# A change to a kernel

A Trainium2 kernel in Tile for eight cores. Each change is traced through the code before it is run; then its result is given, and at the end why.

## The inputs

From the reference program:

~~~python
kernel_name = 'mk_prb_d1_jaxref_r8_249ffe'
~~~

The reference program's inputs, by name, type and shape, before any split over the cores:

~~~text
L0_attn_u: bfloat16 [2, 2048, 128]
L0_attn_in_proj_w: bfloat16 [642, 128]
L0_attn_conv_w: bfloat16 [384, 1, 4]
L0_attn_conv_b: bfloat16 [384]
L0_attn_dt_bias: bfloat16 [2]
L0_attn_A_log: bfloat16 [2]
L0_attn_D_param: bfloat16 [2]
L0_attn_norm_w: bfloat16 [256]
L0_attn_out_proj_w: bfloat16 [128, 256]
L0_ffn_gate_w: bfloat16 [8, 128]
L0_ffn_w1: bfloat16 [8, 341, 128]
L0_ffn_w2: bfloat16 [8, 341, 128]
L0_ffn_w3: bfloat16 [8, 128, 341]
~~~

## The kernel

This version passes the check below. Lines that stand in the diff are not repeated here, as marked.

~~~python
import numpy as np
import concourse.bass as bass
from concourse import mybir
BF = mybir.dt.bfloat16
F32 = mybir.dt.float32
ACT = mybir.ActivationFunctionType
# ... lines 7 to 13 stand in the diff
        "L0_ffn_w2": (ALL, None, None),
        "L0_ffn_w3": (ALL, None, None),
    }
def core_table():
    t = np.zeros((8, 128, 8), np.float32)
    for r in range(8):
        j = r % 4
        t[r, :, 0] = 1.0 if j > 0 else 0.0
        t[r, :, 1] = 1.0 if j > 0 else 0.0
        t[r, :, 2] = 1.0 if j > 1 else 0.0
        t[r, :, 3] = 1.0 if j > 2 else 0.0
        t[r, :, 4] = 1.0 - t[r, :, 2]
        t[r, :, 5] = 1.0 - t[r, :, 3]
    return t
def kernel(tc, ins, outs):
    nc = tc.nc
    pe, dve, act, pool, sp = nc.tensor, nc.vector, nc.scalar, nc.gpsimd, nc.sync
    u = ins["L0_attn_u"].rearrange("b l d -> (b l) d")
    ins = {k: (v[tuple(slice(None) for _ in v.shape)]) for k, v in ins.items()}
# ... lines 33 to 77 stand in the diff
        wo = sb.tile([128, 256], BF, name="wo")
# ... lines 79 to 90 stand in the diff
        pool.affine_select(out=identf[:], in_=onesf[:], pattern=[[1, 128]], compare_op=ALU.is_equal, fill=0.0, base=0, channel_multiplier=-1)
        upf = sb.tile([128, 128], F32, name="upf")
# ... lines 93 to 100 stand in the diff
            t = sb.tile([128, 4], F32, name="rst")
            dve.tensor_scalar(out=x[:], in0=src, scalar1=eps, scalar2=None, op0=ALU.add)
            dve.tensor_scalar(out=g[:], in0=x[:].bitcast(mybir.dt.int32), scalar1=1, scalar2=None, op0=ALU.logical_shift_right)
            dve.tensor_scalar(out=y[:].bitcast(mybir.dt.int32), in0=g[:], scalar1=-1.0, scalar2=float(0x5F3759DF), op0=ALU.mult, op1=ALU.add)
            for _ in range(3):
# ... lines 106 to 155 stand in the diff
        act.activation(out=rstd[:], in_=mv[:, :, 1], func=ACT.Sqrt, bias=epst[:])
        dve.reciprocal(out=rstd[:], in_=rstd[:])
        dve.tensor_tensor(out=rstd[:, 4:5], in0=rstd[:, 4:5], in1=tab[:, 0:1], op=ALU.mult)
# ... lines 159 to 196 stand in the diff
            ag = rot.tile([128, 4, 128], F32, name="ag", tag="ag", bufs=2)
            dve.tensor_tensor(out=ag[:], in0=prv, in1=cum[:, h, :].unsqueeze(2).broadcast_to([128, 4, 128]), op=ALU.subtract)
# ... lines 199 to 244 stand in the diff
        R = sb.tile([128, 3, 128], F32, name="R")
        pay = sb.tile([128, 130], BF, name="pay")
        dve.tensor_copy(R[:, 0, :], psS[:, 0:128])
        for i in range(1, 4):
            dst = R[:, i, :] if i < 3 else pay[:, 0:128]
            dve.scalar_tensor_tensor(out=dst, in0=R[:, i - 1, :], scalar=Ec[:, i, 127:128], in1=psS[:, i * 128:(i + 1) * 128], op0=ALU.mult, op1=ALU.add)
        pp = sb.tile([128, 3], F32, name="pp")
        dve.tensor_copy(pp[:, 0:1], Ec[:, 0, 127:128])
        for i in range(1, 3):
            dve.tensor_tensor(out=pp[:, i:i + 1], in0=pp[:, i - 1:i], in1=Ec[:, i, 127:128], op=ALU.mult)
        dve.tensor_tensor(out=pay[:, 128:130].bitcast(F32), in0=pp[:, 2:3], in1=Ec[:, 3, 127:128], op=ALU.mult)
        sall = sb.tile([128, 8, 130], BF, name="sall")
# ... lines 257 to 321 stand in the diff
        cf = sb.tile([128, 4], F32, name="cf")
        dve.tensor_scalar(out=cf[:, 3:4], in0=selD[:, 1, :], scalar1=tab[:, 2:3], scalar2=tab[:, 4:5], op0=ALU.mult, op1=ALU.add)
        dve.tensor_scalar(out=cf[:, 2:3], in0=selD[:, 2, :], scalar1=tab[:, 3:4], scalar2=tab[:, 5:6], op0=ALU.mult, op1=ALU.add)
        dve.tensor_scalar(out=cf[:, 1:2], in0=cf[:, 2:3], scalar1=tab[:, 2:3], scalar2=None, op0=ALU.mult)
        dve.tensor_scalar(out=cf[:, 0:1], in0=cf[:, 2:3], scalar1=cf[:, 3:4], scalar2=tab[:, 1:2], op0=ALU.mult, op1=ALU.mult)
        sin = sb.tile([128, 128], F32, name="sin")
        dve.tensor_scalar(out=sin[:], in0=sel[:, 0, 0:128], scalar1=cf[:, 0:1], scalar2=None, op0=ALU.mult)
        dve.scalar_tensor_tensor(out=sin[:], in0=sel[:, 1, 0:128], scalar=cf[:, 1:2], in1=sin[:], op0=ALU.mult, op1=ALU.add)
        dve.scalar_tensor_tensor(out=sin[:], in0=sel[:, 2, 0:128], scalar=tab[:, 3:4], in1=sin[:], op0=ALU.mult, op1=ALU.add)
        stot = sb.tile([128, 4, 128], BF, name="stot")
        dve.tensor_copy(stot[:, 0, :], sin[:])
        for i in range(1, 4):
            dve.scalar_tensor_tensor(out=stot[:, i, :], in0=sin[:], scalar=pp[:, i - 1:i], in1=R[:, i - 1, :], op0=ALU.mult, op1=ALU.add)
# ... lines 335 to 395 stand in the diff
~~~

## The check

Each version is built for the chip and then run in the instruction-level simulator with its race detector on. The run must end, and the outputs must be finite and agree with the reference within bounds. A version can fail by a data race, a semaphore race, a deadlock, NaN or inf, wrong values, a read of memory that it has not written, or a refusal by the build. The simulator fills memory that was never written with NaN and refuses most reads of bytes that still belong to an earlier tile. Tile gives a tile its slot at its first write; tiles of one tag take their slots in the order in which the code first writes them, while other ready work may be reordered; a deadlock over slots is found when the kernel is built.

## Change 1, to the kernel above

~~~diff
--- before.py
+++ after.py
@@ -7,7 +7,7 @@
 ALU = mybir.AluOpType
 ALL = ("core_a", "core_b", "hbm")
 GROUPS = [list(range(8))]
-M3 = (128, 128, 85)
+M3 = (113, 113, 115)
 def input_shard_spec():
     return {
         "L0_ffn_w1": (ALL, None, None),
@@ -33,45 +33,49 @@
     win = ins["L0_attn_in_proj_w"]
     pid = nc.partition_id()
     table = nc.inline_tensor(core_table(), name="core_table")
+    AP = bass.AP
     with (
         tc.sbuf_pool(name="sb", bufs=1) as sb,
         tc.sbuf_pool(name="rot", bufs=3) as rot,
         tc.psum_pool(name="ps", bufs=1) as ps,
+        tc.manual_schedule(engines={mybir.EngineType.Activation}),
     ):
-        def mt(name):
-            return ps.tile([128, 512], F32, name=name, tag="m", bufs=3)
-        def mtb(name):
-            return ps.tile([128, 1024], BF, name=name, tag="m", bufs=3)
-        wn = sb.tile([128, 5, 128], BF, name="wn")
-        act.dma_start(out=wn[:], in_=win[0:640, :].rearrange("(j p) c -> p j c", p=128))
+        def bank(name, tag="m"):
+            return ps.tile([128, 512], F32, name=name, tag=tag, bufs={"m": 3, "h1": 2, "h2": 2, "acc": 1}[tag])
+        def bankb(name, tag="m"):
+            return ps.tile([128, 1024], BF, name=name, tag=tag, bufs={"m": 3, "h1": 2, "h2": 2, "acc": 1}[tag])
+        def bcast_row(ap1d, n):
+            return ap1d.unsqueeze(0).broadcast_to([128, n])
+        alog = sb.tile([128, 2], BF, name="alog")
+        act.dma_start(out=alog[:], in_=bcast_row(ins["L0_attn_A_log"], 2))
+        wx = sb.tile([128, 3, 128], BF, name="wx")
+        act.dma_start(out=wx[:], in_=win[256:640, :].rearrange("(p j) c -> p j c", j=3))
         cw = sb.tile([128, 3, 4], BF, name="cw")
-        act.dma_start(out=cw[:], in_=ins["L0_attn_conv_w"].rearrange("(j p) o k -> p j (o k)", p=128))
-        dg = sb.tile([10, 128], BF, name="dg")
-        act.dma_start(out=dg[0:2, :], in_=win[640:642, :])
-        act.dma_start(out=dg[2:10, :], in_=ins["L0_ffn_gate_w"][:, :])
+        act.dma_start(out=cw[:], in_=ins["L0_attn_conv_w"].rearrange("(p j) o k -> p j (o k)", j=3))
         us = sb.tile([128, 5, 128], BF, name="us")
         pool.memset(us[:, 4, :], 0.0)
-        sp.dma_start(out=us[:, 0:4, :], in_=u[bass.ds(pid * 512, 512), :].rearrange("(i p) c -> p i c", p=128))
+        sp.dma_start(out=us[:, 0:4, :].rearrange("p (h j) c -> p h (j c)", h=2), in_=u[bass.ds(pid * 512, 512), :].rearrange("(h p j) c -> p h (j c)", h=2, j=2))
         sp.dma_start(out=us[0:3, 4, :], in_=u[bass.ds(((pid + 7) % 8) * 512 + 509, 3), :])
         tab = sb.tile([128, 8], F32, name="tab")
         sp.dma_start(out=tab[:], in_=table[bass.ds(pid, 1), :, :].rearrange("o p k -> p (o k)"))
-        w1n = sb.tile([128, 3, 128], BF, name="w1n")
-        w2n = sb.tile([128, 3, 128], BF, name="w2n")
+        dg = sb.tile([10, 128], BF, name="dg")
+        pool.dma_start(out=dg[0:2, :], in_=win[640:642, :])
+        pool.dma_start(out=dg[2:10, :], in_=ins["L0_ffn_gate_w"][:, :])
+        wz = sb.tile([128, 2, 128], BF, name="wz")
+        sp.dma_start(out=wz[:], in_=win[0:256, :].rearrange("(p j) c -> p j c", j=2))
+        w1n = sb.tile([115, 3, 128], BF, name="w1n")
+        w2n = sb.tile([115, 3, 128], BF, name="w2n")
         w3n = sb.tile([128, 341], BF, name="w3n")
         for dst, src in ((w1n, ins["L0_ffn_w1"]), (w2n, ins["L0_ffn_w2"])):
-            act.dma_start(out=dst[:, 0:2, :], in_=src[0, 0:256, :].rearrange("(j p) c -> p j c", p=128))
-            act.dma_start(out=dst[0:85, 2, :], in_=src[0, 256:341, :])
-        act.dma_start(out=w3n[:], in_=ins["L0_ffn_w3"][0, :, :])
-        def bcast_row(ap1d, n):
-            return ap1d.unsqueeze(0).broadcast_to([128, n])
-        alog = sb.tile([128, 2], BF, name="alog")
-        sp.dma_start(out=alog[:], in_=bcast_row(ins["L0_attn_A_log"], 2))
+            win3 = AP(tensor=src.tensor, offset=src.offset, ap=[[128, 115], [113 * 128, 3], [1, 128]])
+            sp.dma_start(out=dst[:], in_=win3)
+        sp.dma_start(out=w3n[:], in_=ins["L0_ffn_w3"][0, :, :])
+        dtb = sb.tile([1, 2], BF, name="dtb")
+        pool.dma_start(out=dtb[:], in_=ins["L0_attn_dt_bias"].unsqueeze(0))
+        cbr = sb.tile([1, 384], BF, name="cbr")
+        pool.dma_start(out=cbr[:], in_=ins["L0_attn_conv_b"].unsqueeze(0))
         dpar = sb.tile([128, 2], BF, name="dpar")
         sp.dma_start(out=dpar[:], in_=bcast_row(ins["L0_attn_D_param"], 2))
-        dtb = sb.tile([1, 2], BF, name="dtb")
-        sp.dma_start(out=dtb[:], in_=ins["L0_attn_dt_bias"].unsqueeze(0))
-        cbr = sb.tile([1, 384], BF, name="cbr")
-        sp.dma_start(out=cbr[:], in_=ins["L0_attn_conv_b"].unsqueeze(0))
         cbc = sb.tile([128, 1], BF, name="cbc")
         for h in range(2):
             sp.dma_start(out=cbc[h * 64:(h + 1) * 64, :], in_=ins["L0_attn_conv_b"][320:384].unsqueeze(1))
@@ -79,12 +83,12 @@
         sp.dma_start(out=wo[:], in_=ins["L0_attn_out_proj_w"][:, :])
         nw = sb.tile([128, 2], BF, name="nw")
         sp.dma_start(out=nw[:], in_=ins["L0_attn_norm_w"].rearrange("(h p) -> p h", p=128))
-        up = sb.tile([128, 4, 128], BF, name="up")
-        sp.dma_start(out=up[:], in_=u[bass.ds(pid * 512, 512), :].rearrange("(p j) c -> p j c", j=4))
+        onesb = sb.tile([128, 512], BF, name="onesb")
+        dve.memset(onesb[:], 1.0)
         onesf = sb.tile([128, 128], F32, name="onesf")
         dve.memset(onesf[:], 1.0)
-        onesb = sb.tile([128, 512], BF, name="onesb")
-        dve.memset(onesb[:], 1.0)
+        epst = sb.tile([128, 1], F32, name="epst")
+        dve.memset(epst[:], 1e-5)
         identb = sb.tile([128, 128], BF, name="identb")
         pool.affine_select(out=identb[:], in_=onesb[:, 0:128], pattern=[[1, 128]], compare_op=ALU.is_equal, fill=0.0, base=0, channel_multiplier=-1)
         identf = sb.tile([128, 128], F32, name="identf")
@@ -93,8 +97,9 @@
         pool.affine_select(out=upf[:], in_=onesf[:], pattern=[[1, 128]], compare_op=ALU.is_ge, fill=0.0, base=0, channel_multiplier=-1)
         iota = sb.tile([128, 8], F32, name="iota")
         pool.iota(iota[:], pattern=[[1, 8]], base=0, channel_multiplier=0, allow_small_or_imprecise_dtypes=True)
-        epst = sb.tile([128, 1], F32, name="epst")
-        dve.memset(epst[:], 1e-5)
+        warm = bank("warm")
+        for _ in range(7):
+            pe.matmul(warm[:], lhsT=onesb[:, 0:128], rhs=onesb[:], start=True, stop=True)
         def rsqrt(y, src, eps):
             x = sb.tile([128, 4], F32, name="rsx")
             g = sb.tile([128, 4], mybir.dt.int32, name="rsg")
@@ -106,50 +111,16 @@
                 dve.tensor_tensor(out=t[:], in0=y[:], in1=y[:], op=ALU.mult)
                 dve.scalar_tensor_tensor(out=t[:], in0=t[:], scalar=-0.5, in1=x[:], op0=ALU.mult, op1=ALU.mult)
                 dve.scalar_tensor_tensor(out=y[:], in0=t[:], scalar=1.5, in1=y[:], op0=ALU.add, op1=ALU.mult)
+        aneg = sb.tile([128, 2], F32, name="aneg")
+        act.activation(out=aneg[:], in_=alog[:], func=ACT.Exp)
+        dve.tensor_scalar(out=aneg[:], in0=aneg[:], scalar1=-1.0, scalar2=None, op0=ALU.mult)
         wk = sb.tile([128, 3, 4, 128], BF, name="wk")
         for j in range(3):
-            for k in range(4):
-                dve.tensor_scalar(out=wk[:, j, k, :], in0=wn[:, 2 + j, :], scalar1=cw[:, j, k:k + 1], scalar2=0.5, op0=ALU.mult, op1=ALU.mult)
-        wT = sb.tile([128, 2, 1024], BF, name="wT")
-        for hf in range(2):
-            pt = mtb("ptw")
-            for kk in range(2):
-                for j in range(3):
-                    o = kk * 384 + j * 128
-                    pe.transpose(pt[:, o:o + 128], wk[:, j, hf * 2 + kk, :], identb[:])
-            if hf == 0:
-                for j in range(2):
-                    pe.transpose(pt[:, 768 + j * 128:896 + j * 128], wn[:, j, :], identb[:])
-                dve.tensor_copy(wT[:, 0, :], pt[:])
-            else:
-                pe.transpose(pt[:, 768:778], dg[:, :], identb[0:10, 0:10])
-                dve.tensor_copy(wT[:, 1, 0:778], pt[:, 0:778])
-        def tap(k, lo, hi):
-            return wT[:, k // 2, (k % 2) * 384 + lo:(k % 2) * 384 + hi]
-        wall = []
-        wsend = []
-        for j in range(3):
-            m = M3[j]
-            ws = sb.tile([128, 2 * m + 128], BF, name=f"ws{j}")
-            pt = mtb("ptf")
-            pe.transpose(pt[:, 0:m], w1n[0:m, j, :], identb[0:m, 0:m])
-            pe.transpose(pt[:, 128:128 + m], w2n[0:m, j, :], identb[0:m, 0:m])
-            pe.transpose(pt[0:m, 256:384], w3n[:, j * 128:j * 128 + m], identb[:])
-            if m < 128:
-                pool.memset(ws[64:128, 2 * m:2 * m + 128], 0.0)
-            src = pt[:, 0:256].rearrange("p (a b) -> p a b", a=2)[:, :, 0:m]
-            dve.tensor_copy(ws[:, 0:2 * m].rearrange("p (a b) -> p a b", a=2), src)
-            act.copy(ws[0:m, 2 * m:2 * m + 128], pt[0:m, 256:384])
-            wsend.append(ws)
-        for j in range(3):
-            wall.append(sb.tile([128, 8, 2 * M3[j] + 128], BF, name=f"wall{j}"))
-        with tc.collective(replica_groups=GROUPS, shared_outs=[w[:] for w in wall], sems=3) as cc:
-            for j in range(3):
-                inc = cc.remote_dma_broadcast_einops(wall[j][:], wsend[j][:], remote_sem=cc.sems[j], repeat="R p f -> S p R f")
-                cc.wait_inc(cc.sems[j], inc, acquire=[wall[j][:]])
+            (pool if j == 2 else dve).tensor_tensor(
+                out=wk[:, j], in0=wx[:, j, :].unsqueeze(1).broadcast_to([128, 4, 128]), in1=cw[:, j, :].unsqueeze(2).broadcast_to([128, 4, 128]), op=ALU.mult)
         st6 = sb.tile([128, 5, 6], F32, name="st6")
         mv = sb.tile([128, 5, 2], F32, name="mv")
-        for i in range(5):
+        for i in (0, 1, 2, 3, 4):
             dve.bn_stats(st6[:, i, :], us[:, i, :])
             dve.bn_aggr(mv[:, i, :], st6[:, i, :])
         rstd = sb.tile([128, 5], F32, name="rstd")
@@ -159,38 +130,73 @@
         xn = sb.tile([128, 5, 128], BF, name="xn")
         for i in (4, 0, 1, 2, 3):
             dve.tensor_scalar(out=xn[:, i, :], in0=us[:, i, :], scalar1=mv[:, i, 0:1], scalar2=rstd[:, i:i + 1], op0=ALU.subtract, op1=ALU.mult)
-        ptu = mtb("ptu")
+        ptu = bankb("ptu")
         for i in range(4):
             pe.transpose(ptu[:, i * 128:(i + 1) * 128], us[:, i, :], identb[:])
+        wT = sb.tile([128, 4, 384], BF, name="wT")
+        wzT = sb.tile([128, 256], BF, name="wzT")
+        dgT = sb.tile([128, 10], BF, name="dgT")
+        ptz = bankb("ptz", "acc")
+        for j in range(2):
+            pe.transpose(ptz[:, j * 128:(j + 1) * 128], wz[:, j, :], identb[:])
+        pe.transpose(ptz[:, 256:266], dg[:, :], identb[0:10, 0:10])
         uT = sb.tile([128, 512], BF, name="uT")
+        act.copy(dgT[:], ptz[:, 256:266])
         act.copy(uT[:], ptu[:, 0:512])
-        ptx = mtb("ptx")
+        act.copy(wzT[:].rearrange("c (p j) -> c j p", j=2), ptz[:, 0:256].rearrange("c (j p) -> c j p", j=2))
+        for hf in range(2):
+            pt = bankb("ptw", "h1")
+            for kk in range(2):
+                for j in range(3):
+                    o = kk * 384 + j * 128
+                    pe.transpose(pt[:, o:o + 128], wk[:, j, hf * 2 + kk, :], identb[:])
+            act.copy(wT[:, hf * 2:hf * 2 + 2, :].rearrange("c k (p j) -> c k j p", j=3), pt[:, 0:768].rearrange("c (k j p) -> c k j p", k=2, j=3))
+        ptx = bankb("ptx")
         pe.transpose(ptx[:, 512:516], xn[0:4, 4, :], identb[0:4, 0:4])
         for i in range(4):
             pe.transpose(ptx[:, i * 128:(i + 1) * 128], xn[:, i, :], identb[:])
-        xT = sb.tile([128, 515], BF, name="xT")
-        act.copy(xT[:, 0:3], ptx[:, 512:515])
-        dve.tensor_copy(xT[:, 3:515], ptx[:, 0:512])
-        pdt = mt("pdt")
+        xT = sb.tile([128, 516], BF, name="xT")
+        dve.tensor_copy(xT[:, 1:4], ptx[:, 512:515])
+        for h in range(2):
+            dve.tensor_copy(xT[:, 4 + h * 256:260 + h * 256].rearrange("c (p j) -> c j p", j=2), ptx[:, h * 256:(h + 1) * 256].rearrange("c (j p) -> c j p", j=2))
+        wall = []
+        wsend = []
+        for j in range(3):
+            m = M3[j]
+            ws = sb.tile([128, 2 * m + 128], BF, name=f"ws{j}")
+            pt = bankb("ptf", "h2")
+            pe.transpose(pt[:, 0:m], w1n[0:m, j, :], identb[0:m, 0:m])
+            pe.transpose(pt[:, 128:128 + m], w2n[0:m, j, :], identb[0:m, 0:m])
+            pe.transpose(pt[0:m, 256:384], w3n[:, j * 113:j * 113 + m], identb[:])
+            pool.memset(ws[96:128, 2 * m:2 * m + 128], 0.0)
+            src = pt[:, 0:256].rearrange("p (a b) -> p a b", a=2)[:, :, 0:m]
+            act.copy(ws[:, 0:2 * m].rearrange("p (a b) -> p a b", a=2), src)
+            act.copy(ws[0:m, 2 * m:2 * m + 128], pt[0:m, 256:384])
+            wsend.append(ws)
+        for j in range(3):
+            wall.append(sb.tile([128, 8, 2 * M3[j] + 128], BF, name=f"wall{j}"))
+        with tc.collective(replica_groups=GROUPS, shared_outs=[w[:] for w in wall], sems=3) as cc:
+            for j in range(3):
+                inc = cc.remote_dma_broadcast_einops(wall[j][:], wsend[j][:], remote_sem=cc.sems[j], repeat="R p f -> S p R f")
+                cc.wait_inc(cc.sems[j], inc, acquire=[wall[j][:]])
+        pdt = bank("pdt")
         pdv = pdt[:, 0:8].rearrange("p (h i) -> p h i", h=2)
         for i in range(4):
-            pe.matmul(pdv[:, :, i], lhsT=xT[:, 3 + i * 128:131 + i * 128], rhs=wT[:, 1, 768:770], start=True, stop=False)
+            pe.matmul(pdv[:, :, i], lhsT=xT[:, 4 + i * 128:132 + i * 128], rhs=dgT[:, 0:2], start=True, stop=False)
             pe.matmul(pdv[:, :, i], lhsT=onesb[0:1, 0:128], rhs=dtb[:], start=False, stop=True)
         dt = sb.tile([128, 2, 4], F32, name="dt")
         act.activation(out=dt[:], in_=pdv, func=ACT.Softplus)
-        aneg = sb.tile([128, 2], F32, name="aneg")
-        act.activation(out=aneg[:], in_=alog[:], func=ACT.Exp)
         dtA = sb.tile([128, 2, 4], F32, name="dtA")
-        for h in range(2):
-            dve.tensor_scalar(out=dtA[:, h, :], in0=dt[:, h, :], scalar1=aneg[:, h:h + 1], scalar2=-1.0, op0=ALU.mult, op1=ALU.mult)
-        pcum = mt("pcum")
+        dve.tensor_tensor(out=dtA[:], in0=dt[:], in1=aneg[:].unsqueeze(2).broadcast_to([128, 2, 4]), op=ALU.mult)
+        pcum = bank("pcum")
         pe.matmul(pcum[:, 0:8], lhsT=upf[:], rhs=dtA[:].rearrange("p h i -> p (h i)"), start=True, stop=True)
         cum = sb.tile([128, 2, 4], F32, name="cum")
         dve.tensor_copy(cum[:], pcum[:, 0:8].rearrange("p (h i) -> p h i", h=2))
         L = sb.tile([128, 2, 4, 128], BF, name="L")
+        Ld = sb.tile([128, 2, 4, 128], BF, name="Ld")
         Ec = sb.tile([128, 4, 128], F32, name="Ec")
         for h in range(2):
-            pr = mt("pr")
+            pr = bank("pr")
             prv = pr[:].rearrange("p (i t) -> p i t", i=4)
             for i in range(4):
                 pe.matmul(prv[:, i, :], lhsT=cum[:, h, i:i + 1].broadcast_to([128, 128]), rhs=identf[:], start=True, stop=True)
@@ -199,46 +205,85 @@
             act.activation(out=Ec[h * 64:(h + 1) * 64], in_=prv[h * 64:(h + 1) * 64], func=ACT.Exp)
             act.activation(out=L[:, h], in_=ag[:], func=ACT.Exp)
             pool.affine_select(out=L[:, h], in_=L[:, h], pattern=[[0, 4], [1, 128]], compare_op=ALU.is_ge, fill=0.0, base=0, channel_multiplier=-1)
+            pool.tensor_tensor(out=Ld[:, h], in0=L[:, h], in1=dt[:, h, :].unsqueeze(2).broadcast_to([128, 4, 128]), op=ALU.mult)
+        pg = bank("pg")
+        pgv = pg[:, 0:32].rearrange("p (i e) -> p i e", i=4)
+        for i in range(4):
+            pe.matmul(pgv[:, i, :], lhsT=uT[:, i * 128:(i + 1) * 128], rhs=dgT[:, 2:10], start=True, stop=True)
+        pe.matmul(pg[:, 32:40], lhsT=onesb[:, 0:128], rhs=dgT[:, 2:10], start=True, stop=True)
+        gs = sb.tile([128, 8], F32, name="gs")
+        dve.tensor_copy(gs[:], pg[:, 32:40])
+        lg = sb.tile([128, 4, 8], F32, name="lg")
+        dve.tensor_tensor(out=lg[:], in0=gs[:].unsqueeze(1).broadcast_to([128, 4, 8]), in1=mv[:, 0:4, 0].unsqueeze(2).broadcast_to([128, 4, 8]), op=ALU.mult)
+        dve.tensor_tensor(out=lg[:], in0=pgv, in1=lg[:], op=ALU.subtract)
+        dve.tensor_tensor(out=lg[:], in0=lg[:], in1=rstd[:, 0:4].unsqueeze(2).broadcast_to([128, 4, 8]), op=ALU.mult)
+        m8 = sb.tile([128, 4, 8], F32, name="m8")
+        ix = sb.tile([128, 4, 8], mybir.dt.uint32, name="ix")
+        for i in range(4):
+            dve.max(out=m8[:, i, :], in_=lg[:, i, :])
+        for i in range(4):
+            dve.max_index(out=ix[:, i, :], in_max=m8[:, i, :], in_values=lg[:, i, :])
+        ed = sb.tile([128, 4], F32, name="ed")
+        dve.tensor_tensor(out=ed[:], in0=m8[:, :, 1], in1=m8[:, :, 0], op=ALU.subtract)
+        act.activation(out=ed[:], in_=ed[:], func=ACT.Exp)
+        ixf = sb.tile([128, 4, 2], F32, name="ixf")
+        dve.tensor_copy(ixf[:], ix[:, :, 0:2])
+        oh = sb.tile([128, 2, 4, 8], F32, name="oh")
+        for k in range(2):
+            dve.tensor_tensor(out=oh[:, k], in0=iota[:].unsqueeze(1).broadcast_to([128, 4, 8]), in1=ixf[:, :, k].unsqueeze(2).broadcast_to([128, 4, 8]), op=ALU.is_equal)
+        tw = sb.tile([128, 2, 4], F32, name="tw")
+        dve.tensor_scalar(out=tw[:, 1], in0=ed[:], scalar1=1.0, scalar2=None, op0=ALU.add)
+        dve.reciprocal(out=tw[:, 0], in_=tw[:, 1])
+        dve.tensor_tensor(out=tw[:, 1], in0=ed[:], in1=tw[:, 0], op=ALU.mult)
+        for k in range(2):
+            dve.tensor_tensor(out=oh[:, k], in0=oh[:, k], in1=tw[:, k].unsqueeze(2).broadcast_to([128, 4, 8]), op=ALU.mult)
+        route = sb.tile([128, 4, 8], BF, name="route")
+        dve.tensor_tensor(out=route[:], in0=oh[:, 0], in1=oh[:, 1], op=ALU.add)
+        ptr = bankb("ptr")
+        for i in range(4):
+            pe.transpose(ptr[0:8, i * 128:(i + 1) * 128], route[:, i, :], identb[:])
+        rT = sb.tile([8, 512], BF, name="rT")
+        for h in range(2):
+            dve.tensor_copy(rT[:, h * 256:(h + 1) * 256].rearrange("c (p j) -> c j p", j=2), ptr[0:8, h * 256:(h + 1) * 256].rearrange("c (j p) -> c j p", j=2))
+        Rb = sb.tile([128, 8, 512], BF, name="Rb")
+        xrT = sb.tile([128, 8, 512], BF, name="xrT")
+        for e in range(8):
+            sp.dma_start(out=Rb[:, e, :], in_=rT[e:e + 1, :].unsqueeze(1).broadcast_to([1, 128, 512]))
+        for e in range(8):
+            dve.tensor_tensor(out=xrT[:, e, :], in0=xT[:, 4:516], in1=Rb[:, e, :], op=ALU.mult)
         xB = sb.tile([128, 4, 320], BF, name="xB")
-        cbh = sb.tile([1, 384], BF, name="cbh")
-        dve.tensor_scalar(out=cbh[:], in0=cbr[:], scalar1=0.5, scalar2=None, op0=ALU.mult)
-        for i in range(4):
-            px = mt("px")
+        for i in range(4):
+            px = bank("px", "h1" if i < 2 else "h2")
             for k in range(4):
-                pe.matmul(px[:, 0:320], lhsT=xT[:, i * 128 + k:i * 128 + k + 128], rhs=tap(k, 0, 320), start=(k == 0), stop=False)
-            pe.matmul(px[:, 0:320], lhsT=onesb[0:1, 0:128], rhs=cbh[:, 0:320], start=False, stop=True)
-            th = rot.tile([128, 320], BF, name="th", tag="th")
-            act.activation(out=th[:], in_=px[:, 0:320], func=ACT.Tanh)
-            dve.scalar_tensor_tensor(out=xB[:, i, :], in0=th[:], scalar=1.0, in1=px[:, 0:320], op0=ALU.add, op1=ALU.mult)
+                pe.matmul(px[:, 0:320], lhsT=xT[:, i * 128 + k + 1:i * 128 + k + 129], rhs=wT[:, k, 0:320], start=(k == 0), stop=False)
+            pe.matmul(px[:, 0:320], lhsT=onesb[0:1, 0:128], rhs=cbr[:, 0:320], start=False, stop=True)
+            act.activation(out=xB[:, i, :], in_=px[:, 0:320], func=ACT.Silu)
         c2w = sb.tile([128, 4, 2, 64], BF, name="c2w")
+        for a in range(2):
+            pool.tensor_copy(c2w[:, :, a, :], wT[:, :, 320:384])
+        pc = bank("pc", "acc")
         for k in range(4):
-            dve.tensor_copy(c2w[:, k], tap(k, 320, 384).unsqueeze(1).broadcast_to([128, 2, 64]))
-        pc = mt("pc")
-        for k in range(4):
-            pe.matmul(pc[:], lhsT=c2w[:, k].rearrange("p a b -> p (a b)"), rhs=xT[:, k:k + 512], start=(k == 0), stop=(k == 3))
-        cbc2 = sb.tile([128, 1], F32, name="cbc2")
-        dve.tensor_scalar(out=cbc2[:], in0=cbc[:], scalar1=0.5, scalar2=None, op0=ALU.mult)
-        thc = sb.tile([128, 512], BF, name="thc")
-        act.activation(out=thc[:], in_=pc[:], func=ACT.Tanh, bias=cbc2[:])
-        cv = sb.tile([128, 512], BF, name="cv")
-        dve.tensor_scalar(out=cv[:], in0=pc[:], scalar1=cbc2[:], scalar2=None, op0=ALU.add)
+            pe.matmul(pc[:], lhsT=c2w[:, k].rearrange("p a b -> p (a b)"), rhs=xT[:, k + 1:k + 513], start=(k == 0), stop=(k == 3))
+        cbf = sb.tile([128, 1], F32, name="cbf")
+        pool.tensor_copy(cbf[:], cbc[:])
         C2 = sb.tile([128, 512], BF, name="C2")
-        dve.scalar_tensor_tensor(out=C2[:], in0=thc[:], scalar=1.0, in1=cv[:], op0=ALU.add, op1=ALU.mult)
+        act.activation(out=C2[:], in_=pc[:], func=ACT.Silu, bias=cbf[:])
         CE = sb.tile([128, 512], BF, name="CE")
-        dve.tensor_tensor(out=CE[:], in0=C2[:], in1=Ec[:].rearrange("p i t -> p (i t)"), op=ALU.mult)
-        ptb = mtb("ptb")
+        pool.tensor_tensor(out=CE[:], in0=C2[:], in1=Ec[:].rearrange("p i t -> p (i t)"), op=ALU.mult)
+        sz = sb.tile([128, 2, 512], BF, name="sz")
+        for h in range(2):
+            pz = bank("pz")
+            pe.matmul(pz[:], lhsT=wzT[:, h * 128:(h + 1) * 128], rhs=xT[:, 4:516], start=True, stop=True)
+            act.activation(out=sz[:, h, :], in_=pz[:], func=ACT.Silu)
+        ptb = bankb("ptb")
         for i in range(4):
             pe.transpose(ptb[0:64, i * 128:(i + 1) * 128], xB[:, i, 256:320], identb[:])
         BT = sb.tile([64, 512], BF, name="BT")
         dve.tensor_copy(BT[:], ptb[0:64, 0:512])
-        w = sb.tile([128, 2, 4], F32, name="w")
-        dve.tensor_tensor(out=w[:], in0=dt[:], in1=L[:, :, :, 127], op=ALU.mult)
         Bw = sb.tile([128, 4, 2, 64], BF, name="Bw")
-        xdt = sb.tile([128, 4, 2, 128], BF, name="xdt")
-        for i in range(4):
-            for h in range(2):
-                dve.tensor_scalar(out=Bw[:, i, h, :], in0=xB[:, i, 256:320], scalar1=w[:, h, i:i + 1], scalar2=None, op0=ALU.mult)
-        psS = mt("psS")
+        for h in range(2):
+            pool.tensor_tensor(out=Bw[:, :, h, :], in0=xB[:, :, 256:320], in1=Ld[:, h, :, 127].unsqueeze(2).broadcast_to([128, 4, 64]), op=ALU.mult)
+        psS = bank("psS")
         for i in range(4):
             for h in range(2):
                 pe.matmul(psS[h * 64:(h + 1) * 64, i * 128:(i + 1) * 128], lhsT=Bw[:, i, h, :], rhs=xB[:, i, h * 128:(h + 1) * 128], start=True, stop=True)
@@ -257,65 +302,15 @@
         with tc.collective(replica_groups=GROUPS, shared_outs=[sall[:]], sems=1) as cc:
             inc = cc.remote_dma_broadcast_einops(sall[:], pay[:], remote_sem=cc.sems[0], repeat="R p f -> S p R f")
             cc.wait_inc(cc.sems[0], inc, acquire=[sall[:]])
-        pg = mt("pg")
-        pgv = pg[:, 0:32].rearrange("p (i e) -> p i e", i=4)
-        for i in range(4):
-            pe.matmul(pgv[:, i, :], lhsT=uT[:, i * 128:(i + 1) * 128], rhs=wT[:, 1, 770:778], start=True, stop=True)
-        pe.matmul(pg[:, 32:40], lhsT=onesb[:, 0:128], rhs=wT[:, 1, 770:778], start=True, stop=True)
-        gs = sb.tile([128, 8], F32, name="gs")
-        dve.tensor_copy(gs[:], pg[:, 32:40])
-        lg = sb.tile([128, 4, 8], F32, name="lg")
-        dve.tensor_tensor(out=lg[:], in0=gs[:].unsqueeze(1).broadcast_to([128, 4, 8]), in1=mv[:, 0:4, 0].unsqueeze(2).broadcast_to([128, 4, 8]), op=ALU.mult)
-        dve.tensor_tensor(out=lg[:], in0=pgv, in1=lg[:], op=ALU.subtract)
-        dve.tensor_tensor(out=lg[:], in0=lg[:], in1=rstd[:, 0:4].unsqueeze(2).broadcast_to([128, 4, 8]), op=ALU.mult)
-        m8 = sb.tile([128, 4, 8], F32, name="m8")
-        ix = sb.tile([128, 4, 8], mybir.dt.uint32, name="ix")
-        for i in range(4):
-            dve.max(out=m8[:, i, :], in_=lg[:, i, :])
-            dve.max_index(out=ix[:, i, :], in_max=m8[:, i, :], in_values=lg[:, i, :])
-        ixf = sb.tile([128, 4, 2], F32, name="ixf")
-        dve.tensor_copy(ixf[:], ix[:, :, 0:2])
-        tw = sb.tile([128, 4, 2], F32, name="tw")
-        ed = sb.tile([128, 4], F32, name="ed")
-        dve.tensor_tensor(out=ed[:], in0=m8[:, :, 1], in1=m8[:, :, 0], op=ALU.subtract)
-        act.activation(out=ed[:], in_=ed[:], func=ACT.Exp)
-        dve.tensor_scalar(out=tw[:, :, 1], in0=ed[:], scalar1=1.0, scalar2=None, op0=ALU.add)
-        dve.reciprocal(out=tw[:, :, 0], in_=tw[:, :, 1])
-        dve.tensor_tensor(out=tw[:, :, 1], in0=ed[:], in1=tw[:, :, 0], op=ALU.mult)
-        oh = sb.tile([128, 4, 2, 8], F32, name="oh")
-        for i in range(4):
-            dve.tensor_tensor(out=oh[:, i], in0=iota[:].unsqueeze(1).broadcast_to([128, 2, 8]), in1=ixf[:, i, :].unsqueeze(2).broadcast_to([128, 2, 8]), op=ALU.is_equal)
-            dve.tensor_tensor(out=oh[:, i], in0=oh[:, i], in1=tw[:, i, :].unsqueeze(2).broadcast_to([128, 2, 8]), op=ALU.mult)
-        route = sb.tile([128, 4, 8], F32, name="route")
-        dve.tensor_tensor(out=route[:], in0=oh[:, :, 0, :], in1=oh[:, :, 1, :], op=ALU.add)
-        xr = sb.tile([128, 4, 8, 128], BF, name="xr")
-        for i in range(4):
-            pool.tensor_tensor(out=xr[:, i], in0=xn[:, i, :].unsqueeze(1).broadcast_to([128, 8, 128]), in1=route[:, i, :].unsqueeze(2).broadcast_to([128, 8, 128]), op=ALU.mult)
-        xrT = []
-        for e2 in range(4):
-            ptr = mtb("ptr")
-            for ee in range(2):
-                for i in range(4):
-                    o = ee * 512 + i * 128
-                    pe.transpose(ptr[:, o:o + 128], xr[:, i, e2 * 2 + ee, :], identb[:])
-            t = sb.tile([128, 2, 512], BF, name=f"xrT{e2}")
-            act.copy(t[:].rearrange("p a b -> p (a b)"), ptr[:])
-            xrT.append(t)
-        pgm = mt("pgm")
+        pgm = bank("pgm")
         for i in range(4):
             pe.matmul(pgm[:, i * 128:(i + 1) * 128], lhsT=BT[:, i * 128:(i + 1) * 128], rhs=C2[0:64, i * 128:(i + 1) * 128], start=True, stop=True)
         DI = sb.tile([128, 2, 128], BF, name="DI")
-        Mt = sb.tile([128, 2, 512], BF, name="Mt")
-        for h in range(2):
-            dve.tensor_scalar(out=DI[:, h, :], in0=identb[:], scalar1=dpar[:, h:h + 1], scalar2=None, op0=ALU.mult)
-            dve.tensor_tensor(out=Mt[:, h, :], in0=L[:, h].rearrange("p i t -> p (i t)"), in1=pgm[:], op=ALU.mult)
-            for i in range(4):
-                dve.tensor_scalar(out=xdt[:, i, h, :], in0=xB[:, i, h * 128:(h + 1) * 128], scalar1=dt[:, h, i:i + 1], scalar2=None, op0=ALU.mult)
-        sz = sb.tile([128, 2, 512], BF, name="sz")
-        for h in range(2):
-            pz = mt("pz")
-            pe.matmul(pz[:], lhsT=wT[:, 0, 768 + h * 128:896 + h * 128], rhs=xT[:, 3:515], start=True, stop=True)
-            act.activation(out=sz[:, h, :], in_=pz[:], func=ACT.Silu)
+        Mt = sb.tile([128, 2, 4, 128], BF, name="Mt")
+        for h in range(2):
+            pool.tensor_tensor(out=DI[:, h, :], in0=identb[:], in1=dpar[:, h:h + 1].broadcast_to([128, 128]), op=ALU.mult)
+            dve.tensor_tensor(out=Mt[:, h], in0=Ld[:, h], in1=pgm[:].rearrange("p (i t) -> p i t", i=4), op=ALU.mult)
+            pool.tensor_tensor(out=Mt[:, h], in0=Mt[:, h], in1=DI[:, h, :].unsqueeze(1).broadcast_to([128, 4, 128]), op=ALU.add)
         sel = sb.tile([128, 3, 130], BF, name="sel")
         dve.tensor_copy(sel[:], sall[:, bass.ds((pid // 4) * 4, 3), :])
         selD = sel[:, :, 128:130].bitcast(F32)
@@ -335,61 +330,66 @@
         yg = sb.tile([128, 2, 512], BF, name="yg")
         sq = sb.tile([128, 2, 512], BF, name="sq")
         for h in range(2):
-            py = mt("py")
+            py = bank("py")
+            hs = slice(h * 64, (h + 1) * 64)
             for i in range(4):
                 o = py[:, i * 128:(i + 1) * 128]
-                pe.matmul(o, lhsT=xdt[:, i, h, :], rhs=Mt[:, h, i * 128:(i + 1) * 128], start=True, stop=False)
-                pe.matmul(o, lhsT=xB[:, i, h * 128:(h + 1) * 128], rhs=DI[:, h, :], start=False, stop=False)
-                hs = slice(h * 64, (h + 1) * 64)
+                pe.matmul(o, lhsT=xB[:, i, h * 128:(h + 1) * 128], rhs=Mt[:, h, i, :], start=True, stop=False)
                 pe.matmul(o, lhsT=stot[hs, i, :], rhs=CE[hs, i * 128:(i + 1) * 128], start=False, stop=True)
             dve.tensor_tensor(out=yg[:, h, :], in0=py[:], in1=sz[:, h, :], op=ALU.mult)
             pool.tensor_tensor(out=sq[:, h, :], in0=yg[:, h, :], in1=yg[:, h, :], op=ALU.mult)
         nw16 = sb.tile([128, 2], F32, name="nw16")
-        dve.tensor_scalar(out=nw16[:], in0=nw[:], scalar1=16.0, scalar2=None, op0=ALU.mult)
+        pool.tensor_scalar(out=nw16[:], in0=nw[:], scalar1=16.0, scalar2=None, op0=ALU.mult)
         woT = sb.tile([128, 2, 128], BF, name="woT")
-        pto = mtb("pto")
+        pto = bankb("pto")
         for h in range(2):
             pe.transpose(pto[:, h * 128:(h + 1) * 128], wo[:, h * 128:(h + 1) * 128], identb[:])
             dve.tensor_scalar(out=woT[:, h, :], in0=pto[:, h * 128:(h + 1) * 128], scalar1=nw16[:, h:h + 1], scalar2=None, op0=ALU.mult)
-        pss = mt("pss")
-        pm = mt("pm")
-        ygv = yg[:].rearrange("p h (t j) -> p h j t", j=4)
-        sqv = sq[:].rearrange("p h (t j) -> p h j t", j=4)
-        for j in range(4):
+        pss = bank("pss")
+        pm = bank("pm")
+        ygv = yg[:].rearrange("p h (q t j) -> p h q j t", q=2, j=2)
+        sqv = sq[:].rearrange("p h (q t j) -> p h q j t", q=2, j=2)
+        for i in range(4):
             for h in range(2):
-                pe.matmul(pss[:, j:j + 1], lhsT=sqv[:, h, j, :], rhs=onesb[:, 0:1], start=(h == 0), stop=(h == 1))
-        for j in range(4):
+                pe.matmul(pss[:, i:i + 1], lhsT=sqv[:, h, i // 2, i % 2, :], rhs=onesb[:, 0:1], start=(h == 0), stop=(h == 1))
+        for i in range(4):
             for h in range(2):
-                pe.matmul(pm[:, j * 128:(j + 1) * 128], lhsT=ygv[:, h, j, :], rhs=woT[:, h, :], start=(h == 0), stop=(h == 1))
+                pe.matmul(pm[:, i * 128:(i + 1) * 128], lhsT=ygv[:, h, i // 2, i % 2, :], rhs=woT[:, h, :], start=(h == 0), stop=(h == 1))
         rr = sb.tile([128, 4], F32, name="rr")
         rsqrt(rr, pss[:, 0:4], 256e-5)
         t1 = sb.tile([128, 4, 128], F32, name="t1")
-        for j in range(4):
-            dve.scalar_tensor_tensor(out=t1[:, j, :], in0=pm[:, j * 128:(j + 1) * 128], scalar=rr[:, j:j + 1], in1=up[:, j, :], op0=ALU.mult, op1=ALU.add)
+        for i in range(4):
+            dve.scalar_tensor_tensor(out=t1[:, i, :], in0=pm[:, i * 128:(i + 1) * 128], scalar=rr[:, i:i + 1], in1=us[:, i, :], op0=ALU.mult, op1=ALU.add)
         acc = ps.tile([128, 4, 128], F32, name="acc", tag="acc", bufs=1)
-        n = 0
-        for j in range(3):
-            m = M3[j]
-            for e in range(8):
+        o = outs[0].rearrange("b l d -> (b l) d").rearrange("(r h p j) c -> h p r (j c)", r=8, h=2, j=2)
+        for hf in range(2):
+            xs = xT[:, 4 + hf * 256:260 + hf * 256]
+            n = 0
+            for j in range(3):
+                m = M3[j]
                 wv = wall[j]
-                p1 = ps.tile([128, 512], F32, name="p1", tag="h1", bufs=2)
-                p2 = ps.tile([128, 512], F32, name="p2", tag="h2", bufs=2)
-                pe.matmul(p1[0:m, :], lhsT=wv[:, e, 0:m], rhs=xT[:, 3:515], start=True, stop=True)
-                pe.matmul(p2[0:m, :], lhsT=wv[:, e, m:2 * m], rhs=xrT[e // 2][:, e % 2, :], start=True, stop=True)
-                s1 = rot.tile([128, 512], BF, name="s1", tag="s1")
-                act.activation(out=s1[0:m, :], in_=p1[0:m, :], func=ACT.Silu)
-                a = rot.tile([128, 512], BF, name="a", tag="a")
-                dve.tensor_tensor(out=a[0:m, :], in0=s1[0:m, :], in1=p2[0:m, :], op=ALU.mult)
-                av = a[:].rearrange("p (t j) -> p j t", j=4)
                 for q in range(4):
-                    pe.matmul(acc[:, q, :], lhsT=av[0:m, q, :], rhs=wv[0:m, e, 2 * m:2 * m + 128], start=(n == 0 and q == 0), stop=(n == 23), skip_group_check=True)
-                n += 1
-        res = sb.tile([128, 4, 128], BF, name="res")
-        dve.tensor_tensor(out=res[:], in0=t1[:], in1=acc[:], op=ALU.add)
-        big = sb.tile([128, 8, 512], BF, name="big")
-        with tc.collective(replica_groups=GROUPS, shared_outs=[big[:]], sems=1) as cc:
-            inc = cc.remote_dma_broadcast_einops(big[:], res[:].rearrange("p j c -> p (j c)"), remote_sem=cc.sems[0], repeat="R p f -> S p R f")
-            cc.wait_inc(cc.sems[0], inc, acquire=[big[:]])
-        o = outs[0].rearrange("b l d -> (b l) d").rearrange("(r p j) c -> p r (j c)", r=8, j=4)
-        for q in range(4):
-            (sp if q % 2 == 0 else act).dma_start(out=o[:, 2 * q:2 * q + 2, :], in_=big[:, 2 * q:2 * q + 2, :])
+                    p1 = bank("p1", "h1")
+                    p2 = bank("p2", "h2")
+                    for e2 in range(2):
+                        pe.matmul(p1[0:m, e2 * 256:(e2 + 1) * 256], lhsT=wv[:, 2 * q + e2, 0:m], rhs=xs, start=True, stop=True)
+                    for e2 in range(2):
+                        pe.matmul(p2[0:m, e2 * 256:(e2 + 1) * 256], lhsT=wv[:, 2 * q + e2, m:2 * m], rhs=xrT[:, 2 * q + e2, hf * 256:(hf + 1) * 256], start=True, stop=True)
+                    s1 = rot.tile([128, 512], BF, name="s1", tag="s1")
+                    act.activation(out=s1[0:m, :], in_=p1[0:m, :], func=ACT.Silu)
+                    a = rot.tile([128, 512], BF, name="a", tag="a")
+                    dve.tensor_tensor(out=a[0:m, :], in0=s1[0:m, :], in1=p2[0:m, :], op=ALU.mult)
+                    av = a[:].rearrange("p (e t j) -> p e j t", e=2, j=2)
+                    for e2 in range(2):
+                        for jj in range(2):
+                            pe.matmul(acc[:, hf * 2 + jj, :], lhsT=av[0:m, e2, jj, :], rhs=wv[0:m, 2 * q + e2, 2 * m:2 * m + 128],
+                                      start=(n == 0), stop=(n >= 46), skip_group_check=True)
+                            n += 1
+            res = sb.tile([128, 2, 128], BF, name=f"res{hf}")
+            dve.tensor_tensor(out=res[:], in0=t1[:, 2 * hf:2 * hf + 2], in1=acc[:, 2 * hf:2 * hf + 2], op=ALU.add)
+            big = sb.tile([128, 8, 256], BF, name=f"big{hf}")
+            with tc.collective(replica_groups=GROUPS, shared_outs=[big[:]], sems=1) as cc:
+                inc = cc.remote_dma_broadcast_einops(big[:], res[:].rearrange("p j c -> p (j c)"), remote_sem=cc.sems[0], repeat="R p f -> S p R f")
+                cc.wait_inc(cc.sems[0], inc, acquire=[big[:]])
+            for q in range(2):
+                sp.dma_start(out=o[hf][:, 4 * q:4 * q + 4, :], in_=big[:, 4 * q:4 * q + 4, :])
~~~

### Trace

1. Hunks in order.
 - `M3` becomes (113, 113, 115).
 - Activation goes under `tc.manual_schedule`; PSUM helpers `bank`/`bankb` use tags m (3), h1 (2), h2 (2), acc (1).
 - Loads move and interleave: `wx`, `cw`, `us`, `wz`, `w1n`, `w2n`; `up` goes.
 - `warm` matmuls are added; `wk` loses its 0.5 and becomes broadcast products.
 - Transposes, `xT` (516 wide) and the wall send move.
 - `Ld` is added; gating moves up; `rT`, `Rb` and a new `xrT` replace `xr`.
 - Tanh becomes Silu; `xdt` folds into `Mt`.
 - The output stage and FFN split into halves `hf`, with `res0/1`, `big0/1` and one more collective.

2. PSUM space: 3+2+2+1 tiles of 2 KiB (512 F32 or 1024 BF) make 8 banks, exactly what the Trainium skill gives in its PSUM page. `acc` is [128,4,128] F32, 2 KiB, in the same single slot as `ptz` and `pc`.

3. Can slots deadlock with Activation in code order? Tag m runs warm, ptu, ptx, pdt, pcum, pr, pr, pg, ptr, pz, pz, ptb, psS, pgm, py, py, pto, pss, pm. `pdt` needs `warm` released (no reader); `pcum` needs `ptu`, whose last reader `act.copy(uT[:], ...)` precedes. `pm` follows `py`(h=1), whose reader `yg` precedes; `pss` and `pm` live together, two of three. Tag h1: ptw, ptw, px0, px1, p1...; h2: ptf three times, px2, px3, p2.... Each third `ptf` waits only for the first one's copies, written earlier. Tag acc: ptz, pc, acc, each read before the next. Every slot wait points backwards in code, so code order is a valid schedule and no cycle appears.

4. Token permutation. `us` row is h*256+2p+j at [p, 2h+j]. `ptx` column i*128+p with i=2h+j goes to `xT[4+h*256+2p+j]` through `c (j p) -> c j p` into `c (p j) -> c j p`. Token 0: h=0,p=0,j=0, column 4. Token 511: h=1,p=127,j=1, column 515. Halo goes to columns 1..3. Is unwritten column 0 read? Tap k=0, i=0 starts at `i * 128 + k + 1` = 1; `pc` reads `k + 1:k + 513`, 1 to 515. Column 0 is not touched, and tap 3 of token t lands on 4+t.

5. Weights. `wx` row 3p+j, `cw` likewise; `pt` column kk*384+j*128+p goes to `wT[:, k, 3p+j]`. Channel 319 = 3*106+1 returns to itself. `wzT` column 2p+j holds row 2p+j. `dgT` gets 10 columns, dt in 0:2 and gate in 2:10, as the matmuls slice. The lost 0.5 matches Silu on the whole sum, with full `cbr` and `cbf`.

6. FFN weights. `ap=[[128, 115], [113 * 128, 3], [1, 128]]` reaches row 114+226=340, the last of 341. `w3n` slices 0:113, 113:226, 226:341. Transposes use `w1n[0:m, j, :]`, so the extra rows 113, 114 of j=0,1 are not used twice. An odd m bf16 transpose zeroes the next half-word, column 113 or 115, which `[:, :, 0:m]` skips; 128+115=243 stays under 256. `ws[96:128, ...]` is zeroed first and rows 96..m-1 are then overwritten by `act.copy(ws[0:m, ...` on the same tile, an ordered overlap. In columns `2 * m:2 * m + 128` the bytes at rows m..127 are zero when sent, so no NaN leaves there.

7. Gating. `uT` stays in permuted order, as do `mv`, `rstd`, `lg`, `route`. `ptr[e, i*128+p]` is un-permuted into `rT`, natural like `xT[:, 4:516]`. `Rb` comes by `rT[e:e + 1, :].unsqueeze(1).broadcast_to([1, 128, 512])`. A source may repeat in a DMA, and the destination takes partitions on dim 0; source partitions come from dim 0 of size one with a step of 0 after it. The shapes are [1,128,512] against [128,512], equal in count; whether the builder accepts the leading 1 is not printed, a remaining risk. `route` is now bf16, about 0.4 percent, as `xr` was bf16 after its product anyway.

8. Scan. `Ld` = L*dt[s]; `Bw` uses column 127, the old `w`. `Mt` = Ld*G + D on the diagonal, and `xB^T Mt` equals the old two matmuls. `Mt` is [128,2,4,128], sliced `Mt[:, h, i, :]`. The GpSimd operands `L`, `Ld`, `Mt`, `DI`, `C2`, `Ec`, `xB` all lie in SBUF; PSUM operands `pgm`, `px`, `pg` go only to VectorE or ScalarE, one PSUM input each. `aneg` is negated once, so `dtA` keeps its sign.

9. Does `py` accumulate properly? Per i: start over 128 columns with K=128, then the K=64 state term. The next i's start clears bank bits, but the previous group has closed; data stay. The half-height operands at partition 64 were in the kernel already, and matmuls start and complete in order by the Trainium skill's TensorE page, except that its PSUM page warns of different row tiles in one bank. Here the neighbour of the K=64 row tile is a K=128 matmul covering those rows, so they conflict on row groups rather than run beside each other.

10. Accumulator halves. hf=0: n=0 is e2=0, jj=0 on `acc[:, 0, :]`, start clears the bank's bits; n=1 writes `acc[:, 1, :]` with bits clear, hence overwrite; n=2 accumulates; n=46, 47 stop. hf=1: n resets, start on `acc[:, 2, :]` clears all bits of the bank. Would that hurt columns 0..1? The data stay, and the 48 matmuls of hf=0 are ahead in the queue; `acc[:, 3, :]` then overwrites. VectorE reads `acc[:, 0:2]` while PE would start hf=1: same tile and bank, so the bank-level dependency makes the matmul wait. No collision.

11. In `p1`, two start matmuls fill columns 0:256 and 256:512; neither accumulates, so cleared bits harm nothing. `av` splits `(e t j)` as 2*128*2=512; token 2t+jj goes to `acc[t, 2hf+jj]`, matching `t1`, whose `us[:, i, :]` and `ygv[:, h, i // 2, i % 2, :]` use row (i//2)*256+2t+i%2. Rows m..127 of `s1` and `a` are unwritten and never read, each use being `0:m`.

12. Output: `o[hf]` is [p, r, (j c)], `big` [128,8,256], q=0,1 covering r 0:4 and 4:8. `o` is bound after the `py` loop and not rebound. The two `big` tiles carry different names, so no remote write lands on bytes still being stored. Each of the two output collectives has its own wait with `acquire=[big[:]]`; how semaphores are reused among four collectives is not shown.

13. Names: `mt`, `mtb`, `tap`, `up`, `xdt`, `wn` have no surviving use in the printed lines. `epst` and `aneg` are set before use. SBUF growth is slight, far below the limit.

14. Nothing found leads to a failure. The riskiest new access is the second half's start on a bank whose first half is still to be read; it closes with the tile-wide bank dependency on `in1=acc[:, 2 * hf:2 * hf + 2]`. What remains is the builder's view of the `Rb` shapes and the manual Activation order. The forecast is a pass.

Verdict before the run: it passes the check (chance of passing: 77 in 100).

### Result

The version passed the check.

## Why change 1 passed

A near version deadlocked:

~~~text
concourse.bass_interp.DeadlockException: Deadlock detected!
Tile pc_414 (needed by I-415, InstMatmult from kernel.py::265) is waiting for a slot of tag 'acc' of pool 'ps' (bufs=1); all of that tag's slots are held by ptz_207.
Tile p1_597 (needed by I-599, InstMatmult from kernel.py::375) is waiting for a slot of tag 'h1' of pool 'ps' (bufs=2); all of that tag's slots are held by p1_569, p1_583.
Tile p2_598 (needed by I-601, InstMatmult from kernel.py::377) is waiting for a slot of tag 'h2' of pool 'ps' (bufs=2); all of that tag's slots are held by p2_570, p2_584.
If the tiles on a line above must be live at the same time, raise bufs= for their tag or give some of them another tag.
[cut]
~~~

From that version to this one:

~~~diff
--- before.py
+++ after.py
@@ -144,4 +144,5 @@
         act.copy(dgT[:], ptz[:, 256:266])
         act.copy(uT[:], ptu[:, 0:512])
+        act.copy(wzT[:].rearrange("c (p j) -> c j p", j=2), ptz[:, 0:256].rearrange("c (j p) -> c j p", j=2))
         for hf in range(2):
             pt = bankb("ptw", "h1")
@@ -248,5 +249,5 @@
         xrT = sb.tile([128, 8, 512], BF, name="xrT")
         for e in range(8):
-            sp.dma_start(out=Rb[:, e, :], in_=rT[e:e + 1, :].broadcast_to([128, 512]))
+            sp.dma_start(out=Rb[:, e, :], in_=rT[e:e + 1, :].unsqueeze(1).broadcast_to([1, 128, 512]))
         for e in range(8):
             dve.tensor_tensor(out=xrT[:, e, :], in0=xT[:, 4:516], in1=Rb[:, e, :], op=ALU.mult)
@@ -271,5 +272,4 @@
         pool.tensor_tensor(out=CE[:], in0=C2[:], in1=Ec[:].rearrange("p i t -> p (i t)"), op=ALU.mult)
         sz = sb.tile([128, 2, 512], BF, name="sz")
-        act.copy(wzT[:].rearrange("c (p j) -> c j p", j=2), ptz[:, 0:256].rearrange("c (j p) -> c j p", j=2))
         for h in range(2):
             pz = bank("pz")
~~~

The tightest place is tag `acc`, one slot, taken in turn by `ptz`, `pc` and `acc`. `pc` gets the slot only after the last read of `ptz`. Activation is under `tc.manual_schedule(engines={mybir.EngineType.Activation})`, which from the code and the message is taken to keep its instructions in written order.

In this version `act.copy(wzT[:]...` stands right after `act.copy(uT[:], ptu[:, 0:512])`, ahead of the `pc` matmuls and of `act.activation(out=C2[:], in_=pc[:], ...)`. So `ptz` is fully read before anything on Activation waits for `pc`.

In the near version that copy stood after the `C2` activation. `C2` waits for `pc`, `pc` waits for `ptz` to be released, and the release waits for a copy queued behind `C2`: a cycle. The message names its core: `pc_414`, needed by `I-415`, waits for tag `acc`, "held by ptz_207". The `p1_597` and `p2_598` lines are likely consequences: their earlier tiles need Silu activations stuck behind `C2`.

The `Rb` source also differs between the versions, but it uses no slot of tag `acc` and does not enter this cycle. The deciding rule, that a slot is freed only after all reads of its tile, comes from the message and Tile's slot rule. The near version gave no program, so nothing of it reaches a chip.

The trace in hindsight. The forecast was right. Step 3 decided it: "Tag acc: ptz, pc, acc, each read before the next", which the moved `wzT` copy makes true, though that copy is not quoted there. Step 14 names the second half's start as the riskiest access, while the near run broke at `ptz` and `pc`.

Step 13 is false: "SBUF growth is slight". Before padding, the printed tiles shrink by roughly 5 KiB per partition: `up`, `th`, `thc`, `cv` and `cbh` go, `rT` adds 1 KiB, and `Rb` replaces `xr` at 8 KiB. Its "far below the limit" rests on no total.

The pass settles, for the checker, the `Rb` shape doubt of step 7, the unseen semaphore reuse of step 12 and the Activation order doubt of step 14.

To carry over. When an engine is put under a manual schedule and single-slot PSUM tiles are shared by tag, check that every read of the earlier tile on that engine is written before the first instruction there that depends on the next tile of the tag.
